# A change to a kernel

A Trainium2 kernel in raw Bass. Each change is traced through the code before it is run; then its result is given, and at the end why.

## The inputs

From the reference program:

~~~python
kernel_name = 'mk_decoder_postln_d4_seqx_r8_01f4f5'
~~~

The reference program's inputs, by name, type and shape:

~~~text
x: float32 [16, 128, 128]
ctx_1024: float32 [16, 128, 128]
mask_BxS2_bk1: bool [16, 128]
mask_BxS2_bk0: bool [16, 128]
L0_attn_Wq: float32 [128, 1024]
L0_attn_bq: float32 [1024]
L0_attn_Wkv: float32 [128, 256]
L0_attn_bkv: float32 [256]
L0_attn_Wo: float32 [1024, 128]
L0_xattn_Wq: float32 [128, 128]
L0_xattn_bq: float32 [128]
L0_xattn_Wk: float32 [128, 128]
L0_xattn_bk: float32 [128]
L0_xattn_Wv: float32 [128, 128]
L0_xattn_bv: float32 [128]
L0_xattn_Wo: float32 [128, 128]
L0_xattn_bo: float32 [128]
L0_ffn_router_w: float32 [8, 128]
L0_ffn_gate_w: float32 [8, 128, 256]
L0_ffn_gate_b: float32 [8, 256]
L0_ffn_up_w: float32 [8, 128, 256]
L0_ffn_up_b: float32 [8, 256]
L0_ffn_down_w: float32 [8, 256, 128]
L0_ffn_down_b: float32 [8, 128]
L1_attn_qkv_w: float32 [128, 384]
L1_attn_qkv_b: float32 [384]
L1_attn_proj_w: float32 [128, 128]
L1_attn_proj_b: float32 [128]
L1_attn_rel_bias: float32 [127, 16]
L1_xattn_Wq: float32 [128, 128]
L1_xattn_bq: float32 [128]
L1_xattn_Wk: float32 [128, 128]
L1_xattn_bk: float32 [128]
L1_xattn_Wv: float32 [128, 128]
L1_xattn_bv: float32 [128]
L1_xattn_Wo: float32 [128, 128]
L1_xattn_bo: float32 [128]
L1_ffn_We: float32 [8, 128, 128]
L1_ffn_be: float32 [8, 128]
L1_ffn_Wg: float32 [128, 8]
L1_ffn_bg: float32 [8]
L2_attn_W_Q: float32 [128, 128]
L2_attn_W_K: float32 [128, 128]
L2_attn_W_V: float32 [128, 128]
L2_attn_W_O: float32 [128, 128]
L2_xattn_Wq: float32 [128, 1024]
L2_xattn_Wkv: float32 [128, 2048]
L2_xattn_Wo: float32 [1024, 128]
L2_xattn_bo: float32 [128]
L2_ffn_w_gate: float32 [384, 128]
L2_ffn_w_up: float32 [384, 128]
L2_ffn_w_down: float32 [128, 384]
L3_attn_Wq: float32 [128, 128]
L3_attn_Wk: float32 [128, 128]
L3_attn_Wv: float32 [128, 128]
L3_attn_Wo: float32 [128, 128]
L3_xattn_g1: float32 [128]
L3_xattn_b1: float32 [128]
L3_xattn_g2: float32 [128]
L3_xattn_b2: float32 [128]
L3_xattn_Wq: float32 [128, 1024]
L3_xattn_Wkv: float32 [128, 2048]
L3_xattn_Wout: float32 [1024, 128]
L3_ffn_ln_gamma: float32 [128]
L3_ffn_ln_beta: float32 [128]
L3_ffn_fc1_q: int32 [128, 512]
L3_ffn_fc1_scales: float32 [1, 512]
L3_ffn_fc1_bias: float32 [512]
L3_ffn_fc2_q: int32 [512, 128]
L3_ffn_fc2_scales: float32 [4, 128]
L3_ffn_fc2_bias: float32 [128]
~~~

## The kernel

This version passes the check below. Parts that the changes do not touch are left out, as marked.

~~~python
from contextlib import ExitStack
import numpy as np
import concourse.bass as bass
from concourse import mybir
F32 = mybir.dt.float32
BF16 = mybir.dt.bfloat16
I32 = mybir.dt.int32
U8 = mybir.dt.uint8
ALU = mybir.AluOpType
ACT = mybir.ActivationFunctionType
AX = mybir.AxisListType
B, S, D = 16, 128, 128
G = 16
# ... lines 14 to 19 left out
PB = 8
PT_RING = 5
WINDOW = 64
# ... lines 23 to 68 left out
REST = {
    "output": {"all": 3, "mqa": 2, "h64c": 1, "down": 5, "lin": 4},
    "stats": {"all": 3, "mqa": 2, "h64c": 1, "lin": 5, "h64m": 4, "down": 5},
    "normalise": {"all": 5, "mqa": 3, "h8": 4, "moe": 7, "h64c": 3, "ffn": 6, "down": 7, "lin": 7},
    "normalise_again": {"all": 6, "mqa": 5, "h8p": 7, "moe": 8, "h64m": 7, "ffn": 4},
    "turn": {"all": 6, "mqa": 5, "h8p": 7, "moe": 10, "h64c": 5, "h64m": 7, "down": 8, "lin": 9},
    "take": {"all": 6, "mqa": 5, "h8p": 7, "moe": 10, "h64c": 5, "h64m": 7, "ffn": 8, "down": 8, "lin": 9},
}
BANKS = {
    "mqa": {"scores": (0, 1, 2), "second": (4,), "values": (5,), "use": (6, 7)},
    "h8": {"scores": (0, 1, 2, 3), "second": (4, 5), "use": (6, 7), "values": (6, 7)},
    "h8p": {"scores": (0, 1, 2, 3), "second": (4, 5), "use": (6, 7), "values": (6, 7)},
    "h8r": {"scores": (0, 1, 2, 3), "second": (4, 5), "use": (6, 7), "values": (6, 7)},
    "moe": {"scores": (0, 1, 2, 3), "second": (4, 5), "use": (6, 7)},
    "lin": {"second": (4, 5), "use": (6, 7)},
    "h64c": {"scores": (0, 1, 2, 3), "second": (4,), "use": (6, 7), "values": (5,)},
    "h64m": {"scores": (0, 1, 2, 3), "second": (4,), "use": (6, 7), "values": (5,)},
    "ffn": {"scores": (0, 1, 2), "second": (3, 4), "use": (5, 6, 7)},
    "down": {"use": (6, 7)},
# ... lines 88 to 93 stand in the diff
    def __init__(self, name, kind, mask=None, ctx=False, bias=False, out_bias=False):
        self.name, self.kind, self.mask, self.ctx, self.bias, self.out_bias = name, kind, mask, ctx, bias, out_bias
LOOP_A = [
    Layer("L0_attn", "mqa", mask="causal"),
    Layer("L0_xattn", "h8", mask="causal", ctx=True, bias=True, out_bias=True),
    Layer("L0_ffn", "moe"),
    Layer("L1_attn", "h8p", mask="relpos", bias=True, out_bias=True),
    Layer("L1_xattn", "h8", ctx=True, bias=True, out_bias=True),
    Layer("L1_ffn", "lin"),
    Layer("L2_attn", "h8r", mask="causal"),
    Layer("L2_xattn", "h64c", ctx=True, out_bias=True),
]
LOOP_C = [
    Layer("L2_ffn", "down"),
    Layer("L3_attn", "h8r", mask="causal"),
    Layer("L3_xattn", "h64m", mask="keys"),
    Layer("L3_ffn", "ffn"),
]
class Plan:
    def __init__(self, layers):
        self.layers = layers
        self.steps = [(L, b) for L in range(len(layers)) for b in range(G)]
        self.before = {s: self.steps.index((L - 1, b)) for s, (L, b) in enumerate(self.steps) if L}
        self.units, self.first, self.last = [], [], []
        for s, (L, b) in enumerate(self.steps):
            self.first.append(len(self.units))
            self.units += [(s, i) for i in range(UNITS[layers[L].kind])]
            self.last.append(len(self.units) - 1)
# ... lines 122 to 126 left out
        self.masks, self.context = {}, {}
        for s, (L, b) in enumerate(self.steps):
            if self.kind(s) == "h64m" or self.kind(s) == "h64c" and b == 0:
                self.masks.setdefault(self.first[s] - 8, []).append(s)
            if self.kind(s) == "h64c":
                self.context.setdefault(self.first[s], []).append(s)
        self.early, self.after = {}, {}
        for s in range(len(self.steps)):
            for name, ahead, eng in EARLY_AHEAD if self.ahead(s) else EARLY[self.kind(s)]:
                made = self.last[self.before[s]] + self.later("take", self.before[s]) if s in self.before else -16
# ... lines 137 to 142 stand in the diff
                if name == "gateT":
                    self.choice.setdefault(at - 2, []).append(s)
            for what in self.rest(s):
                self.after.setdefault(self.last[s] + self.later(what, s), []).append((what, s))
        self.uses, claims = [], []
        for n in self.slots():
            for what, s in self.after.get(n, []):
                if what == "output" and self.kind(s) in PROJECTED or what == "turn":
                    self.uses.append((s, "y", "dve") if what == "output" else (s, "xT", "act"))
                    claims.append(("use", len(self.uses) - 1))
            claims += [("scores", m) for m in self.due["scores"].get(n, [])]
            claims += [("values", m) for m in self.due["values"].get(n, []) if self.closes(m)]
            claims += [("second", m) for m in self.due["second"].get(n, []) if self.kind(self.units[m][0]) != "h64c" or self.closes(m)]
            for s, name, eng in self.early.get(n, []):
                self.uses.append((s, name, eng))
                claims.append(("use", len(self.uses) - 1))
        self.at = {(s, name): u for u, (s, name, _) in enumerate(self.uses)}
        self.bank, self.prior = {}, {}
# ... lines 161 to 176 left out
    def placed(self, stage):
        slots, at, before = {}, -99, -99
        for m, (s, i) in enumerate(self.units):
# ... lines 180 to 182 left out
            now = max(m - LEAD[stage].get(kind, LEAD[stage]["all"]), at, before + 1)
            if stage == "scores" and kind in H8 + ("h64c", "h64m"):
                now = at if i % 2 else max(now, at + 1)
            now = max(now, self.when.get(m, now))
            self.when[m] = now
            slots.setdefault(now, []).append(m)
            at, before = now, at
        return slots
    def closes(self, m):
        s, i = self.units[m]
        return i % 4 == 3 if self.kind(s) in H8 + ("h64m",) else i % 2 == 1 if self.kind(s) == "h64c" else True
    def masked_by_dve(self, s):
# ... lines 195 to 200 stand in the diff
        return sum(self.kind(t) in SOFTMAX for t in range(s)) % n
    def layer(self, s):
        return self.layers[self.steps[s][0]]
    def kind(self, s):
        return self.layer(s).kind
    def next_kind(self, s):
        L = self.steps[s][0] + 1
        return self.layers[L].kind if L < len(self.layers) else None
    def affine_next(self, s):
        return self.next_kind(s) in ("h64m", "ffn")
    def rest(self, s):
        parts = ["output", "stats", "normalise"]
        if self.affine_next(s):
            parts.append("normalise_again")
# ... lines 215 to 234 left out
        return sum(self.kind(s) in STAGES[stage] for s, _ in self.units[:n + 1])
# ... lines 236 to 242 left out
        if self.kind(s) not in TURNED:
# ... lines 244 to 247 left out
def heads_view(ap, n):
    return ap.rearrange("p (n k) -> p n k", n=n)
# ... lines 250 to 257 left out
def quantised_ffn(sb, sem, w, w_in, dram, kept, scope, space, state, ident, neg_half, banks, wide, load_more, cols_of, halves=None):
# ... lines 259 to 265 left out
        return dve.tensor_reduce(to, of, axis=AX.X, op=ALU.max, apply_absolute_value=True)
# ... lines 267 to 308 left out
    CX, KV, stage, kept_halves, stored = halves
# ... lines 310 to 313 left out
    wide_full, wide_taken, fc_ready = sem("wide_full"), sem("wide_taken"), kept["fc_ready"]
# ... lines 315 to 328 left out
    def sync(sp):
        for layer in LOOP_C[1:]:
            sp.dma_start(w[layer.name][:, :], dram[layer.name]).then_inc(w_in[layer.name], 16)
# ... lines 332 to 341 left out
    def vector(dve):
        done = [5]
        def link(op):
            done[0] += 1
            op.then_inc(chain_dve, 1)
            dve.wait_ge(chain_dve, done[0])
        def scale(k):
            if k in BY_ROW:
                dve.wait_ge(top_spread, BY_ROW.index(k) + 1)
                of = top_col
            else:
                dve.wait_ge(max_all, BY_POOL.index(k) + 1)
                of = gmax[:, k:k + 1]
# ... lines 355 to 361 left out
        def row_max(k):
            dve.wait_ge(top_turned, BY_ROW.index(k) + 1)
# ... lines 364 to 451 left out
    def tensor(pe):
# ... lines 453 to 460 left out
        def spread_max(k):
            pe.wait_ge(max_part, k + 1)
            pe.transpose(top_row, pmax[:, k:k + 1], ident).then_inc(top_turned, 1)
            pe.wait_ge(top_ready, BY_ROW.index(k) + 1)
# ... lines 465 to 484 left out
        for u in range(4):
            pe.wait_ge(bank_taken, N_ALL - 6 + u)
            at = cols_of["L3_xattn"][("WqT", "WkT")[u // 2]][0]
# ... lines 488 to 514 left out
    def scalar(act):
        act.activation(warm[:, 0:1], neg_half[:, 0:1], ACT.Sigmoid)
        for u in range(N_W):
            act.wait_ge(bank_full, u + 1)
            act.activation(wt[:, 3 * u:3 * u + 3, :], heads_view(banks[u][:, 0:3 * P], 3), ACT.Copy).then_inc(bank_taken, 1)
        def turned_x(t):
            act.wait_ge(bank_full, x_at[t] + 1)
            act.activation(xqt[:, t * 512:(t + 1) * 512], banks[x_at[t] % 8][:, :], ACT.Copy).then_inc(bank_taken, 1)
        def hidden(k):
            act.wait_ge(bank_full, h_at(k) + 1)
            act.activation(quarter(k), banks[h_at(k) % 8][:, :], ACT.Copy).then_inc(bank_taken, 1)
# ... lines 526 to 550 left out
        for u in range(4):
            act.wait_ge(wide_full, u + 1)
            to = (wide_q, wide_k)[u // 2]
            act.activation(to[:, 4 * (u % 2):4 * (u % 2) + 4, :], heads_view(banks[u][:, :], 4), ACT.Copy, scale=0.125 if u < 2 else 1.0).then_inc(wide_taken, 1)
        act.wait_ge(w_in["L3_xattn"], 16)
        g, e = (w["L3_xattn"][:, c:c + 1] for c in (cols_of["L3_xattn"]["g1"][0], cols_of["L3_xattn"]["b1"][0]))
        for u in range(4, N_WIDE):
            act.wait_ge(wide_full, u + 1)
            act.activation(KV[:, 4 * (u - 4):4 * (u - 4) + 4, 0, :], heads_view(banks[u][:, :], 4), ACT.Identity, scale=g, bias=e).then_inc(wide_taken, 1)
        def halves_taken(low, high):
            for i in range(low, high):
# ... lines 562 to 565 left out
                act.activation(slots[slot_of(m)][:, part_i], half_bank(i)[:, :], ACT.Copy).then_inc(wide_taken, 1)
# ... lines 567 to 585 left out
def decoder_kernel(nc, dram, out, cols):
    ctx = ExitStack()
    with ctx:
# ... lines 589 to 592 left out
        def part(tensor, pack, name):
            a, n = cols[pack][name]
            return tensor[:, a:a + n]
        w_in = {k: sem(f"w_in_{k}") for k in cols}
        body_names = ["x_out",
# ... lines 598 to 601 left out
                      "scores_ready", "negmax_ready", "moved", "exp_done", "rsum_ready", "norm_done",
                      "second_ready", "pt_act", "pt_dve", "values_ready", "out_taken", "sums_taken", "divided",
                      "silu_done", "gate_done", "acc_done", "acc_start", "scaled", "summed",
                      "resid_ready",
# ... lines 606 to 612 stand in the diff
        body_range = range(nums[0], nums[-1] + 1)
        banks = [ctx.enter_context(nc.psum_tensor(f"bank{i}", [P, 512], F32)) for i in range(8)]
        const = sb("const", [P, sum(n for _, n in cols["const"].values())])
        ident = part(const, "const", "ident")
# ... lines 617 to 621 left out
        neg_half = sb("neg_half", [P, G])
        ones = sb("ones", [P, 32])
        kept = {"wq": sb("wq", [P, 9, D]), "wr": sb("wr", [P, 9, D])}
        for name, n in (("bmax", 36), ("bscale", 36), ("binv", 36), ("xmax", B)):
            kept[name] = sb(name, [P, n])
        for name in ("chain", "wq_ready", "state_max", "fc_ready"):
            kept[name] = sem("b_" + name)
# ... lines 629 to 631 left out
        CX = first_pack[:, 0:G * D].rearrange("p (g d) -> p g d", g=G)
# ... lines 633 to 638 left out
        def load_given(sp, name, to):
            of = dram[name][0:1]
            if name == "mask_bk1":
                sp.dma_start(to[:, :], of.rearrange("a (g k) -> k (a g)", k=S), allow_slow_non_contiguous=True).then_inc(given_in[name], 16)
                return
            of = of.rearrange("a n -> (a n)").partition_broadcast(P) if name[:4] == "mask" else of.rearrange("a p n -> p (a n)")
            sp.dma_start(to[:, :, :].rearrange("p a n -> p (a n)"), of).then_inc(given_in[name], 16)
        near_in = sem("near_in")
        keys_in, values_in = ([sem(f"{n}_in{k}") for k in range(2)] for n in ("keys", "values"))
        qkv_in, bias_in, table_in, tables_ready, ones_ready = (sem(n) for n in ("qkv_in", "bias_in", "table_in", "tables_ready", "ones_ready"))
        def load_first(sp, w, given, near):
            first = LOOP_A[0].name
# ... lines 651 to 655 left out
            sp.dma_start(w[first][:, 0:a + n], dram[first][:, 0:a + n]).then_inc(qkv_in, 16)
            sp.dma_start(w[first][:, o:z + m], dram[first][:, o:z + m]).then_inc(bias_in, 16)
            sp.dma_start(const[:, e:], dram["const"][:, e:]).then_inc(table_in, 16)
            sp.dma_start(const[:, 0:e], dram["const"][:, 0:e]).then_inc(w_in["const"], 16)
            sp.dma_start(w[first][:, a + n:o], dram[first][:, a + n:o]).then_inc(w_in[first], 16)
# ... lines 661 to 664 left out
            for layer in LOOP_A[1:]:
                if layer.kind == "h64c":
                    a, n = cols[layer.name]["Wo"]
                    sp.dma_start(w[layer.name][:, a + n:], dram[layer.name][:, a + n:]).then_inc(w_in[layer.name], 16)
                    sp.dma_start(w[layer.name][:, 0:a], dram[layer.name][:, 0:a]).then_inc(w_in[layer.name], 16)
                    to, of = (x[:, a:a + n].rearrange("p (u c d) -> p u c d", u=2, c=4) for x in (w[layer.name], dram[layer.name]))
                    for j in range(4):
                        for odd in range(2):
                            for t in range(2):
                                sp.dma_start(to[32 * j:32 * j + 32, :, 2 * odd + t, :], of[64 * odd + 32 * t:64 * odd + 32 * t + 32, :, j, :]).then_inc(w_in[layer.name], 16)
                elif layer.kind == "h8p":
                    a, n = cols[layer.name]["relpos"]
                    sp.dma_start(w[layer.name][:, :], dram[layer.name][:, 0:a]).then_inc(w_in[layer.name], 16)
                    of = dram[layer.name][:, a:a + n].rearrange("p (h k) -> p h k", k=S)
                    for half in range(2):
                        rows = slice(WINDOW * half, WINDOW * half + WINDOW)
                        sp.dma_start(near[rows, :, :], of[rows, :, rows]).then_inc(near_in, 16)
                else:
                    sp.dma_start(w[layer.name][:, :], dram[layer.name]).then_inc(w_in[layer.name], 16)
# ... lines 684 to 686 left out
            sp.dma_start(kept["wq"][:, :, :].rearrange("p c d -> p (c d)"), dram["L2_ffn"]).then_inc(w_in["L2_ffn"], 16)
        def make_tables(dve, w, qpe, kpe, pair_pick):
# ... lines 689 to 695 left out
            for half in range(2):
                rows = slice(WINDOW * half, WINDOW * half + WINDOW)
# ... lines 698 to 701 left out
        def run_loop(tag, plan, w, scope, last_loop, given, ffn, down=None, space=None, wide_q=None, wide_k=None, halves=None):
# ... lines 703 to 718 left out
            if last_loop:
                KV, stage, kept_halves, stored = halves
                H = stage[:, 0, :].rearrange("p (a j k) -> p a j k", a=PB, j=2)
                V64 = space[:, 0:4096].rearrange("p (a o d) -> p a o d", a=2, o=2)
# ... lines 723 to 731 left out
            else:
                st6c = sb(tag + "st6c", [P, G, 6], scope=scope)
                mvc = sb(tag + "mvc", [P, G, 2], scope=scope)
                vec = sb(tag + "vec", [P, G], scope=scope)
                rstdc = sb(tag + "rstdc", [P, G], scope=scope)
                qpe = sb("qpe", [P, 8, S], scope=scope)
                kpe = sb("kpe", [P, S], scope=scope)
                Qs = sb(tag + "qs", [P, 2, 8, S], scope=scope)
                inv = sb(tag + "inv", [P, 2, 2, S], scope=scope)
                ends = sb(tag + "ends", [P, 4096], scope=scope)
                K64 = ends[:, 0:2048].rearrange("p (a c k) -> p a c k", a=2, c=8)
                V64 = ends[:, 2048:4096].rearrange("p (a o d) -> p a o d", a=2, o=1)
# ... lines 744 to 747 left out
                near = sb(tag + "near", [P, 16, WINDOW], scope=scope)
# ... lines 749 to 757 left out
                beat = sb(tag + "beat", [P, 2, NE, 2, NE], scope=scope)
                rank = sb(tag + "rank", [P, G, NE], scope=scope)
                pick = sb(tag + "pick", [P, G, NE], scope=scope)
# ... lines 761 to 766 stand in the diff
                gate_wide = sb(tag + "gate_wide", [P, 2, P], scope=scope)
            kinds = [layer.kind for layer in plan.layers]
            pieces = {plan.first[kinds.index("h64c") * G + 4 + 2 * k]: k for k in range(5)} if not last_loop else {}
            names = [plan.layers[L].name for L, _ in plan.steps]
            def used(eng, s, name):
                u = plan.at[s, name]
# ... lines 773 to 794 left out
            def wide(kind):
                return 4 * WINDOW if kind == "h8p" else 512
            def loaded(s):
                return 16 * sum(plan.ahead(t) and plan.ring(t, 2) == plan.ring(s, 2) for t in range(s + 1))
# ... lines 799 to 804 stand in the diff
                wait_once(eng, w_in["const"], 16)
            def weights(eng, s):
                wait_once(eng, w_in[names[s]], 18 * 16 if plan.kind(s) == "h64c" else 16)
            def W(s, name):
                return part(w[names[s]], names[s], name)
            def routed(s):
                return sum(plan.kind(t) in ("moe", "lin") for t in range(s + 1))
            def bank_of(what, k):
                return banks[plan.bank[what, k]]
# ... lines 814 to 841 left out
            def probs_free(eng, n):
                before = [m for m in range(n - PB, -1, -PB) if plan.unit(m)[2] in SOFTMAX][:1]
                for m in before:
                    if plan.unit(m)[2] == "h64c":
                        m += not plan.closes(m)
                        wait_once(eng, sems["values_ready"], plan.count("values", m))
# ... lines 848 to 852 left out
            with nc.Block() as block:
                @block.sync
                def _(sp):
                    if not last_loop:
                        load_first(sp, w, given, near)
                    else:
                        ffn["sync"](sp)
                        for s in range(len(plan.steps)):
                            if plan.ahead(s):
                                m, r = plan.steps[s][1] - (G - AHEAD), plan.ring(s, 2)
                                sp.wait_ge(stored[slot_of(m)], stored_by(m + 1, slot_of(m)))
                                sp.wait_ge(sems["scores_ready"], plan.count("scores", plan.last[s - 2]))
                                sp.dma_start(KX[:, r, 0, :, :].rearrange("p c k -> p (c k)"), kept_halves[m][:, 0:1024]).then_inc(keys_in[r], 16)
                                sp.wait_ge(sems["values_ready"], plan.count("values", plan.last[s - 2]))
                                sp.dma_start(V64[:, r, 0, :], kept_halves[m][:, 1024:2048]).then_inc(values_in[r], 16)
                        for b in range(G):
                            sp.wait_ge(sems["x_ready"], (len(plan.layers) - 1) * G + b + 1)
# ... lines 870 to 872 left out
                def _(pe):
                    def open_use(s, name):
                        bank_free("use", plan.at[s, name])
                        return bank_of("use", plan.at[s, name])
                    def project(s, name):
                        kind, b = plan.kind(s), plan.steps[s][1]
                        bank = open_use(s, name)
                        if kind == "mqa":
# ... lines 881 to 887 stand in the diff
                            kv = CT
                            wait_once(pe, given_in["ctxT"], 16)
                        xt = XT[:, b, :]
# ... lines 891 to 920 left out
                        elif kind == "h64c":
                            half = int(name[1])
# ... lines 923 to 947 left out
                    def scores(n):
# ... lines 949 to 955 left out
                        if kind == "h64m":
# ... lines 957 to 962 left out
                            bank_free("scores", n + 1)
                            for j in range(2):
                                for odd in range(2):
                                    rows = slice(64 * odd, 64 * odd + 64)
                                    mm = pe.matmul(heads_view(bank_of("scores", n + odd)[:, j * 256:(j + 1) * 256], 2), Q64[rows, plan.ring(s, 2), i + j, :],
                                                   KX[rows, plan.ring(s, 2), :, i + j, :], start=True, stop=True)
# ... lines 969 to 971 left out
                        if kind == "h64c":
                            after_reader(pe, s, f"q{i // 2}")
                            after_reader(pe, s, f"k{i // 2}")
                            bank_free("scores", n + 1)
                            for j in range(4):
# ... lines 977 to 983 stand in the diff
                            return
                        if i == 0:
                            if kind in SOFTMAX:
# ... lines 987 to 995 left out
                            if kind == "ffn":
                                if b == 0:
                                    weights(pe, s)
                                    wait_once(pe, kept["fc_ready"], 3)
# ... lines 1000 to 1065 left out
                    def values(n):
                        s, i, kind, b = plan.unit(n)
                        if kind == "h64c":
                            if plan.closes(n):
# ... lines 1070 to 1072 left out
                                for odd in range(2):
                                    for j in range(4):
                                        mm = pe.matmul(bank_of("second", n)[32 * j:32 * j + 32, odd * S:(odd + 1) * S], ones[:, :], Pb[:, (n - 1 + odd) % PB, j * S:(j + 1) * S],
                                                       start=True, stop=True)
                                mm.then_inc(sems["second_ready"], 1)
                                after_reader(pe, s, f"v{i // 2}")
                                bank_free("values", n)
                                for odd in range(2):
                                    for t in range(2):
# ... lines 1082 to 1088 stand in the diff
                        if not plan.closes(n):
                            return
                        stage = plan.copier(n)
                        if kind == "h64m":
# ... lines 1093 to 1122 left out
                        else:
                            for u in range(2):
                                for j in range(2):
                                    for c in range(2):
                                        for odd in range(2):
                                            at = 2 * u + j
# ... lines 1129 to 1178 left out
                def _(act):
                    def take(s, name):
# ... lines 1181 to 1191 left out
                        elif name == "gateT":
                            wait_once(act, ones_ready, 1)
                            op = act.activation(gatewT[0:NE, b % 2, :], bank[0:NE, 0:P], ACT.Copy)
                        elif kind == "h64m" and name[0] == "k":
                            i = int(name[1])
                            if plan.ahead(s):
                                op = act.activation(KX[:, plan.ring(s, 2), 1, 4 * i:4 * i + 4, :], heads_view(bank[:, :], 4), ACT.Copy)
                            else:
                                op = act.activation(KX[:, plan.ring(s, 2), :, 2 * i:2 * i + 2, :].rearrange("p o c k -> p c o k"), bank[:, :].rearrange("p (c o k) -> p c o k", c=2, o=2), ACT.Copy)
                        elif kind == "h64m" and name[0] == "q":
                            i = int(name[1])
                            op = act.activation(Q64[:, plan.ring(s, 2), 4 * i:4 * i + 4, :], heads_view(bank[:, :], 4), ACT.Copy)
                        elif name[0] == "q":
                            half = int(name[1])
# ... lines 1206 to 1212 stand in the diff
                        else:
                            to = plan.next_kind(s)
                            if to == "h64m":
# ... lines 1216 to 1224 left out
                            else:
                                op = act.activation(XT[:, b, :], bank[:, 0:S], ACT.Copy)
                        op.then_inc(sems["proj_by_act"], 1)
                    def front(n):
# ... lines 1229 to 1246 left out
                        elif kind == "moe":
                            if i == 0 and b == 0:
                                weights(act, s)
                            act.wait_ge(sems["scores_ready"], plan.count("scores", n))
# ... lines 1251 to 1256 left out
                        elif kind == "ffn":
                            act.wait_ge(sems["scores_ready"], plan.count("scores", n))
# ... lines 1259 to 1263 left out
                    def turned(n):
# ... lines 1265 to 1273 left out
                        if plan.copier(n) == "pt_act":
                            act.wait_ge(sems["second_ready"], plan.count("second", n))
                            m = plan.count("second", n) - 1
                            act.activation(PT[:, n % PT_RING, 0:wide(kind)], bank_of("second", n)[:, 0:wide(kind)], ACT.Copy).then_inc(sems["pt_act"], 1)
                    def outs(n):
# ... lines 1279 to 1282 left out
                        act.wait_ge(sems["values_ready"], plan.count("values", n))
# ... lines 1284 to 1315 left out
                def _(dve):
                    chain = [0]
                    def link(op):
                        chain[0] += 1
                        op.then_inc(sems["chain_dve"], 1)
                        dve.wait_ge(sems["chain_dve"], chain[0])
                    def take(s, name):
# ... lines 1323 to 1326 left out
                        if kind == "mqa" and name != "kv":
                            half = int(name[1])
# ... lines 1329 to 1399 left out
                    def front(n):
# ... lines 1401 to 1404 left out
                        if kind in STAGES["negmax"]:
                            heads = 2 if kind == "h64m" else 4
                            dve.wait_ge(sems["scores_ready"], plan.count("scores", n))
                            of = heads_view(bank[:, :], heads)
                            if kind in STAGES["moved"]:
                                of = heads_view(Pb[:, n % PB, 0:wide(kind)], heads)
# ... lines 1411 to 1413 left out
                                else:
                                    wait_once(dve, sems["keymask_ready"], attended(s, "h64m") + 1)
                                    add = over(key_mask[:, b % MASK_RING, :, :].rearrange("p a k -> p (a k)"), heads)
                                dve.tensor_tensor(of, heads_view(bank[:, 0:wide(kind)], heads), add, ALU.add).then_inc(sems["moved"], 1)
# ... lines 1418 to 1424 left out
                            dve.tensor_reduce(negmax[:, n % PB, 0:heads], of, axis=AX.X, op=ALU.max, negate=True).then_inc(sems["negmax_ready"], 1)
                        elif kind == "h64c":
                            wait_once(dve, sems["keymask_ready"], 1)
                            dve.wait_ge(sems["scores_ready"], plan.count("scores", n))
# ... lines 1429 to 1436 left out
                    def divide(n):
                        s, i, kind, b = plan.unit(n)
                        if kind == "h64c" and plan.closes(n):
                            k = plan.count("divided", n)
                            dve.wait_ge(sems["second_ready"], plan.count("second", n))
                            dve.reciprocal(inv[:, k % 2, :, :], heads_view(bank_of("second", n)[:, 0:2 * S], 2)).then_inc(sems["sums_taken"], 1)
                            dve.wait_ge(sems["sums_taken"], k)
                            dve.wait_ge(sems["values_ready"], plan.count("values", n))
# ... lines 1445 to 1453 left out
                    def back(n):
                        s, i, kind, b = plan.unit(n)
                        if plan.copier(n) == "pt_dve":
                            m = plan.count("second", n) - 1
                            dve.wait_ge(sems["second_ready"], m + 1)
                            dve.tensor_copy(PT[:, n % PT_RING, 0:wide(kind)], bank_of("second", n)[:, 0:wide(kind)]).then_inc(sems["pt_dve"], 1)
# ... lines 1460 to 1483 left out
                    def add_and_stats(s):
                        b, kind = plan.steps[s][1], plan.kind(s)
                        if kind in PROJECTED:
                            u = plan.at[s, "y"]
                            if plan.layer(s).out_bias:
                                dve.wait_ge(sems["resid_ready"], 1 + sum(plan.layer(t).out_bias for t in range(s)))
# ... lines 1490 to 1492 left out
                            dve.tensor_tensor(R[:, b % R_RING, :], bank_of("use", u)[:, 0:D], R[:, b % R_RING, :] if plan.layer(s).out_bias else X[:, b, :], ALU.add).then_inc(sems["proj_by_dve"], 1)
# ... lines 1494 to 1502 left out
                    def normalise(s):
                        b = plan.steps[s][1]
                        dve.wait_ge(sems["rstd_ready"], s + 1)
                        dve.tensor_scalar(X[:, b, :], R[:, b % R_RING, :], mv[:, b, 0:1], rstd[:, b:b + 1], ALU.subtract, ALU.mult).then_inc(sems["x_ready"], 1)
                        if plan.affine_next(s):
                            dve.wait_ge(sems["x_ready"], s + 1)
                            link(dve.bn_stats(st6b[:, b, :], X[:, b, :]))
                            link(dve.bn_aggr(mv2[:, b, :], st6b[:, b, :]))
                            dve.tensor_scalar(ve2[:, b:b + 1], mv2[:, b, 1:2], EPS, None, ALU.add).then_inc(sems["stat2_ready"], 1)
                    def normalise_again(s):
                        b = plan.steps[s][1]
                        dve.wait_ge(sems["rstd2_ready"], 1 + sum(plan.affine_next(t) for t in range(s)))
                        dve.tensor_scalar(LH[:, b % R_RING, :], X[:, b, :], mv2[:, b, 0:1], rstd2[:, b:b + 1], ALU.subtract, ALU.mult).then_inc(sems["norm2_ready"], 1)
                    def context_stats(s):
                        b = plan.steps[s][1]
                        wait_once(dve, given_in["ctx"], 16)
# ... lines 1519 to 1528 stand in the diff
                        make_tables(dve, w, qpe, kpe, pair_pick)
# ... lines 1530 to 1537 stand in the diff
                            choose(s)
                        for what, s in plan.after.get(n, []):
                            if what == "stats":
                                add_and_stats(s)
                            if what == "normalise":
                                normalise(s)
                                if not last_loop and plan.next_kind(s) is None:
                                    ffn["state_max"](dve, plan.steps[s][1], sems["x_ready"], s + 1)
# ... lines 1546 to 1561 left out
                def _(pool):
                    chain = [0]
                    def link(op):
                        chain[0] += 1
                        op.then_inc(sems["chain_pool"], 1)
                        pool.wait_ge(sems["chain_pool"], chain[0])
# ... lines 1568 to 1580 left out
                    def start_sum(s):
# ... lines 1582 to 1584 left out
                        wait_once(pool, kept["fc_ready"], 3)
                        link(pool.tensor_tensor(R[:, b % R_RING, :], X[:, b, :], half_b2[:, :], ALU.add))
                        pool.tensor_tensor(R[:, b % R_RING, :], R[:, b % R_RING, :], X[:, b, :], ALU.add).then_inc(sems["acc_start"], 1)
                    def probabilities(n):
                        s, i, kind, b = plan.unit(n)
                        if kind in SOFTMAX:
                            heads = 2 if kind == "h64m" else 4
                            pool.wait_ge(sems["rsum_ready"], plan.count("norm", n))
                            p = heads_view(Pb[:, n % PB, 0:wide(kind)], heads)
                            pool.tensor_tensor(p, p, along(rinv[:, n % PB, 0:heads], wide(kind) // heads), ALU.mult).then_inc(sems["norm_done"], 1)
                    def expert_sum(m):
# ... lines 1596 to 1598 left out
                        link(pool.tensor_tensor(t[:, 0:2, :], t[:, 0:2, :], t[:, 2:4, :], ALU.add))
                        link(pool.tensor_tensor(t[:, 0, :], t[:, 0, :], t[:, 1, :], ALU.add))
                        after_reader(pool, s, "biases")
                        pool.tensor_tensor(R[:, b % R_RING, :], R[:, b % R_RING, :], t[:, 0, :], ALU.add).then_inc(sems["summed"], 1)
# ... lines 1603 to 1609 stand in the diff
                            if b >= MASK_RING:
                                wait_once(pool, sems["moved"], plan.count("moved", plan.last[s - MASK_RING]))
                            pool.wait_ge(given_in["mask_bk0"], 16)
                            op = pool.tensor_scalar(key_mask[:, b % MASK_RING, 0, :], mask_u8[:, b, :], -NEG, NEG, ALU.mult, ALU.add)
# ... lines 1614 to 1617 left out
                    if not last_loop:
                        pool.memset(neg_half[:, :], -0.5)
# ... lines 1620 to 1627 left out
                    for n in plan.slots():
                        for s in plan.context.get(n, []):
                            context_rstd(s)
                        for what, s in plan.after.get(n, []):
                            b = plan.steps[s][1]
                            if what == "stats":
                                pool.wait_ge(sems["var_ready"], s + 1)
                                pool.tensor_tensor(rstd[:, b:b + 1], ve[:, b:b + 1], neg_half[:, 0:1], ALU.pow).then_inc(sems["rstd_ready"], 1)
                            if what == "normalise" and plan.affine_next(s):
                                pool.wait_ge(sems["stat2_ready"], 1 + sum(plan.affine_next(t) for t in range(s)))
                                pool.tensor_tensor(rstd2[:, b:b + 1], ve2[:, b:b + 1], neg_half[:, 0:1], ALU.pow).then_inc(sems["rstd2_ready"], 1)
# ... lines 1639 to 1654 left out
        with ExitStack() as scope:
# ... lines 1656 to 1660 left out
            ffn = quantised_ffn(sb, sem, w, w_in, dram, kept, scope, None, X, ident, neg_half, banks, None, None, cols)
            run_loop("a_", Plan(LOOP_A), w, scope, False, given, ffn)
        with ExitStack() as scope:
# ... lines 1664 to 1679 left out
            KV = sb("kv", [P, G, 2, S], scope=scope)
            kept_halves = nc.dram_tensor("kept_halves", (AHEAD, P, 2048), F32)
            stored = [sem(f"stored{k}") for k in range(4)]
            with ExitStack() as own:
                ffn = quantised_ffn(sb, sem, w, w_in, dram, kept, own, space, X, ident, neg_half, banks,
                                    (wide_q, wide_k, fc1, fc2, fc1_q, fc2_q, half_b2, q_in), load_context, cols, (CX, KV, stage, kept_halves, stored))
            run_loop("c_", Plan(LOOP_C), w, scope, True, given, ffn, ffn["down"], space, wide_q, wide_k, (KV, stage, kept_halves, stored))
def rope_tables():
# ... lines 1688 to 1695 left out
    rows = lambda a: np.tile(a.astype(f), (16, 1))
# ... lines 1697 to 1753 left out
def kernel(**inputs):
# ... lines 1755 to 1758 left out
    arrays, cols = {}, {}
    for name, parts in packs.items():
        cols[name], at = {}, 0
# ... lines 1762 to 1777 left out
    for name, a in arrays.items():
        dram[name] = nc.dram_tensor("in_" + name, a.shape, mybir.dt.from_np(a.dtype), kind="ExternalInput").ap()
# ... lines 1780 to 1784 left out
~~~

## The check

Each version is built for the chip and then run in the instruction-level simulator with its race detector on. The run must end, and the outputs must be finite and agree with the reference within bounds. A version can fail by a data race, a semaphore race, a deadlock, NaN or inf, wrong values, a read of memory that it has not written, or a refusal by the build. The simulator fills memory that was never written with NaN and refuses most reads of bytes that still belong to an earlier tile.

## Change 1, to the kernel above

~~~diff
--- before.py
+++ after.py
@@ -88,6 +88,9 @@
 }
 AHEAD = 10
 EARLY_AHEAD = [("q0", 11, "act"), ("k0", 9, "dve"), ("q1", 7, "dve"), ("k1", 5, "act"), ("v2", 3, "dve"), ("v3", 1, "act")]
+KEPT = 4
+KEPT_FROM = 0
+KEPT_JOBS = ("k0", "k1", "v0", "v1")
 MASKED_BY_DVE = ("L0_attn",)
 PT_ACT = {"h8": (3,), "h8p": (3,), "h8r": (1, 2, 3)}
 class Layer:
@@ -137,6 +140,8 @@
                 if name in ("gateT", "biases"):
                     made += 2 + (name == "biases")
                 at = max(self.first[s] - ahead, made)
+                if self.kept(s) and name in KEPT_JOBS:
+                    at = self.made_in_linear(s, name)
                 self.early.setdefault(at, []).append((s, name, eng))
                 if name == "qk":
                     self.spread.setdefault(at, []).append(s)
@@ -195,6 +200,11 @@
         return self.layer(s).mask == "causal" and self.layer(s).name in MASKED_BY_DVE
     def ahead(self, s):
         return self.kind(s) == "h64m" and self.steps[s][1] >= G - AHEAD
+    def kept(self, s):
+        return self.kind(s) == "h64c" and self.steps[s][1] < KEPT
+    def made_in_linear(self, s, name):
+        L = [layer.kind for layer in self.layers].index("lin")
+        return self.first[self.steps.index((L, KEPT_FROM + 4 * self.steps[s][1] + KEPT_JOBS.index(name)))] + 0
     def later(self, what, s):
         return REST[what].get(self.kind(s), REST[what]["all"]) + (self.affine_next(s) and what in ("turn", "take"))
     def ring(self, s, n):
@@ -606,7 +616,7 @@
                       "logits_ready", "route_exp", "route_ready",
                       "var_ready", "rstd_ready", "x_ready", "stat2_ready", "rstd2_ready", "norm2_ready",
                       "chain_dve", "chain_pool", "keymask_ready",
-                      "ctx_stats", "ctx_rstd", "ctx_norm"]
+                      "ctx_stats", "ctx_norm"]
         sems = {n: sem("body_" + n) for n in body_names}
         nums = sorted(x.num for x in sems.values())
         assert nums == list(range(nums[0], nums[-1] + 1))
@@ -761,6 +771,12 @@
                 scaled_ring = ends[:, 0:1024].rearrange("p (a j d) -> p a j d", a=2, j=4)
                 pair_ring = ends[:, 1024:2048].rearrange("p (a j d) -> p a j d", a=2, j=4)
                 wsum = sb(tag + "wsum", [P, G], scope=scope)
+                a = cols["L0_ffn"]["gate_w"][0]
+                kept_context = []
+                for k in range(3):
+                    of = w["L0_ffn"][:, a + 2048 * k:a + 2048 * k + 2048]
+                    kept_context.append((of[:, 0:1024].rearrange("p (c k) -> p c k", c=8), of[:, 1024:2048]))
+                kept_context.append((qpe[:, :, :], near[:, :, :].rearrange("p a k -> p (a k)")))
                 winv = sb(tag + "winv", [P, G], scope=scope)
                 gatew = sb(tag + "gatew", [P, G, NE], scope=scope)
                 gatewT = sb(tag + "gatew_t", [P, 2, S], scope=scope)
@@ -799,6 +815,12 @@
             def stage_free(eng):
                 for k in range(2, 4):
                     wait_once(eng, stored[k], stored_by(AHEAD, k))
+            def context_keys(s):
+                if plan.kept(s):
+                    return kept_context[plan.steps[s][1]][0]
+                return K64[:, plan.ring(s, 2), :, :]
+            def context_values(s):
+                return kept_context[plan.steps[s][1]][1] if plan.kept(s) else V64[:, plan.ring(s, 2), 0, :]
             def attended(s, kind):
                 return sum(plan.kind(t) == kind for t in range(s))
             def constants_in(eng):
@@ -881,7 +903,7 @@
                             wait_once(pe, qkv_in, 16)
                         elif b == 0:
                             weights(pe, s)
-                        if name not in ("gateT", "biases") and kind != "h64m":
+                        if name not in ("gateT", "biases") and kind != "h64m" and not (plan.kept(s) and name in KEPT_JOBS):
                             state_t_ready(pe, s)
                         kv = XT
                         if plan.layer(s).ctx and name != "q0" and name != "q1":
@@ -977,7 +999,7 @@
                                 c = 2 * i + j
                                 for odd in range(2):
                                     rows = slice(64 * odd, 64 * odd + 64)
-                                    mm = pe.matmul(bank_of("scores", n + odd)[:, j * S:(j + 1) * S], K64[rows, plan.ring(s, 2), c, :], Qs[rows, plan.ring(s, 2), c, :],
+                                    mm = pe.matmul(bank_of("scores", n + odd)[:, j * S:(j + 1) * S], context_keys(s)[rows, c, :], Qs[rows, plan.ring(s, 2), c, :],
                                                    start=True, stop=True)
                                     if j == 3:
                                         mm.then_inc(sems["scores_ready"], 1)
@@ -1082,7 +1104,7 @@
                                         for j in range(4):
                                             d = 64 * (4 * (i - 1) + 2 * j + odd) + 32 * t
                                             c = 2 * odd + t
-                                            mm = pe.matmul(bank_of("values", n)[32 * j:32 * j + 32, c * S:(c + 1) * S], V64[:, plan.ring(s, 2), 0, d:d + 32],
+                                            mm = pe.matmul(bank_of("values", n)[32 * j:32 * j + 32, c * S:(c + 1) * S], context_values(s)[:, d:d + 32],
                                                            Pb[:, (n - 1 + odd) % PB, j * S:(j + 1) * S], start=True, stop=True)
                                 mm.then_inc(sems["values_ready"], 1)
                             return
@@ -1206,7 +1228,10 @@
                             op = act.activation(Qs[:, plan.ring(s, 2), 4 * half:4 * half + 4, :], heads_view(bank[:, :], 4), ACT.Copy, scale=0.125)
                         elif kind == "h64c" and name[0] == "k":
                             half = int(name[1])
-                            op = act.activation(K64[:, plan.ring(s, 2), 4 * half:4 * half + 4, :], heads_view(bank[:, :], 4), ACT.Copy)
+                            op = act.activation(context_keys(s)[:, 4 * half:4 * half + 4, :], heads_view(bank[:, :], 4), ACT.Copy)
+                        elif kind == "h64c" and name[0] == "v":
+                            half = int(name[1])
+                            op = act.activation(context_values(s)[:, half * 512:(half + 1) * 512], bank[:, :], ACT.Copy)
                         elif name[0] == "v":
                             i = int(name[1])
                             op = act.activation(V64[:, plan.ring(s, 2), i // 2, (i % 2) * 512:(i % 2 + 1) * 512], bank[:, :], ACT.Copy)
@@ -1519,10 +1544,6 @@
                         link(dve.bn_stats(st6c[:, b, :], CX[:, b, :]))
                         link(dve.bn_aggr(mvc[:, b, :], st6c[:, b, :]))
                         dve.tensor_scalar(vec[:, b:b + 1], mvc[:, b, 1:2], EPS, None, ALU.add).then_inc(sems["ctx_stats"], 1)
-                    def normalise_context(s):
-                        b = plan.steps[s][1]
-                        dve.wait_ge(sems["ctx_rstd"], b + 1)
-                        dve.tensor_scalar(CX[:, b, :], CX[:, b, :], mvc[:, b, 0:1], rstdc[:, b:b + 1], ALU.subtract, ALU.mult).then_inc(sems["ctx_norm"], 1)
                     if last_loop:
                         ffn["vector"](dve)
                     else:
@@ -1530,8 +1551,6 @@
                     for n in plan.slots():
                         if n in pieces:
                             ffn["weights"](dve, pieces[n])
-                        for s in plan.context.get(n - 1, []):
-                            normalise_context(s)
                         for s in plan.context.get(n, []):
                             context_stats(s)
                         for s in plan.choice.get(n - 1, []):
@@ -1603,7 +1622,8 @@
                     def context_rstd(s):
                         b = plan.steps[s][1]
                         pool.wait_ge(sems["ctx_stats"], b + 1)
-                        pool.tensor_tensor(rstdc[:, b:b + 1], vec[:, b:b + 1], neg_half[:, 0:1], ALU.pow).then_inc(sems["ctx_rstd"], 1)
+                        link(pool.tensor_tensor(rstdc[:, b:b + 1], vec[:, b:b + 1], neg_half[:, 0:1], ALU.pow))
+                        pool.tensor_scalar(CX[:, b, :], CX[:, b, :], mvc[:, b, 0:1], rstdc[:, b:b + 1], ALU.subtract, ALU.mult).then_inc(sems["ctx_norm"], 1)
                     def mask(s):
                         b = plan.steps[s][1]
                         if plan.kind(s) == "h64m":
~~~

### Trace

1. The hunks, in order.
 - Constants: `KEPT = 4`, `KEPT_FROM = 0`, `KEPT_JOBS` (k0, k1, v0, v1).
 - Plan: kept jobs of the first four `h64c` steps get a new slot `at`.
 - Plan: `kept` and `made_in_linear` are added.
 - `body_names` loses `ctx_rstd`.
 - `run_loop`: `kept_context`, four pairs of views: three over `w["L0_ffn"]`, one over `qpe` and `near`.
 - `context_keys`, `context_values`: select a kept pair or the ring `K64`/`V64`.
 - PE `project`: no `state_t_ready` for kept jobs.
 - PE scores and values of `h64c` read through the selectors.
 - ACT `take`: k writes through the selector; a new v branch.
 - DVE: `normalise_context` and its call at `n - 1` removed.
 - Pool `context_rstd`: `pow` is linked, then a `tensor_scalar` writes `CX` and increments `ctx_norm`.

2. Slots of the kept jobs. `LOOP_A` puts `lin` at L=5 and `h64c` at L=7. For b=0, `4 * b + KEPT_JOBS.index(name)` gives lin steps 0, 1, 2, 3; for b=1, 4..7; for b=2, 8..11; for b=3, 12..15. The last is step (5, 15), so every `self.steps.index` call finds its pair. `kept` uses `self.kind(s) == "h64c"`, absent from `LOOP_C`, so the missing "lin" is never looked up there. The index is safe.

3. Are inputs present at lin time? k and v project the context: `kv = CT` with `wait_once(pe, given_in["ctxT"], 16)`, and `L2_xattn` has `ctx=True`. The weights are waited on by `elif b == 0: weights(pe, s)`. The first kept job is b=0, k0, at lin step 0, so this wait precedes those of b=1..3. The total is 18 DMAs: two plain ones plus 4*2*2 = 16, matching `18 * 16`. Only the state-dependent wait is skipped, and only for names in `KEPT_JOBS`; q0 and q1 keep it. `XT[:, b, :]` is merely a view for k and v. This closes.

4. Shapes. One w pair is 2048 columns: 1024 viewed as `p (c k)` with c=8, k=128, and 1024 flat. `take` k writes `[:, 4 * half:4 * half + 4, :]`, half 0 and 1, covering c=0..7. Scores read `[rows, c, :]` for c = 2*i + j. ACT v writes 0:512 and 512:1024. Values read `d:d + 32`, with d = 64*(4*(i-1)+2*j+odd)+32*t; the largest, i=3, j=3, odd=1, t=1, is 64*15+32 = 992, ending at 1024. `qpe` is 8*128 = 1024 and `near` 16*64 = 1024. Start partitions are unchanged. Whether `gate_w` spans 6144 columns is set in omitted packing; any overrun within the pack would touch only L0_ffn's own parts.

5. Is `w["L0_ffn"]` still live when ACT writes it? Its layer is L=2, and writes start in slots of L=5. ACT writes only after the matmul that filled the bank. PE issues that matmul after all moe matmuls, and the Trainium skill's TensorE page states that MATMULs start and complete in program order. ACT and DVE readers of the moe biases feed the residual, which L=3 and L=4 state depends on. The load was complete before moe ran: `wait_ge` through `weights` at 16. No later layer names `L0_ffn`. This closes.

6. Are `qpe` and `near` dead at lin steps 12..15? `near` is filled for `h8p` (L=3). Its window addition precedes the softmax of that layer, which L=4 and L=5 depend on. `qpe` could be feared as a rotary table for `h8r` at L=6. The last loop also runs an `h8r` layer, and `sb("qpe"...)` is allocated only in the `else` branch, so `h8r` does not need it. `make_tables` writes it before the slots start. The suspicion closes on the printed allocation, though the reader itself is omitted.

7. Write before read. Scores call `after_reader(pe, s, f"k{i // 2}")`, and values `after_reader(pe, s, f"v{i // 2}")`. Both resolve through `plan.at[s, name]`, which is rebuilt from the moved slots: `self.uses` is filled while walking `self.early`. The waited count thus follows the job to its new place. The kept write is earlier than the old one, and no two kept steps share a buffer: b=0..3 map to distinct pairs.

8. Unkept steps on the ring. Step b=4 writes ring slot 0, formerly last used by b=2. b=2 no longer uses it, so the hazard is weaker. `K64` also lies on `ends`, with `scaled_ring` and `pair_ring` over columns 0:2048. Previously b=0 wrote there after lin; now b=4 is first, later still. No new overlap arises.

9. Could ACT block on a ring-free wait? If the omitted start of `take` waited for the scores of s-2, b=2 at lin step 8 would wait for scores of b=0, far ahead, and stop. Lines 1181 to 1191 are left out. A printed structure makes such a wait unnecessary for PE-fed writes: the projection follows old reads on the in-order PE. This remains a risk, not a finding.

10. The engine of the jobs. ACT already had an `h64c` k branch and a general v branch writing `V64[:, ring, i // 2, ...]`, which for i=0,1 is the `h64c` layout. The new branch precedes it and covers only `h64c`. `EARLY["h64c"]` is omitted, so whether DVE takes any of these jobs is not printed.

11. Banks. Both kinds use (6, 7) for "use", and a claim is appended in slot order for each job: `claims.append(("use", len(self.uses) - 1))`. lin steps have no "values" claims. Each lin step receives exactly one extra job, so a slot gains one claim. In the list for a slot, lin and `h8r` entries come before the `h64c` entry because s rises; PE and the taking engine walk the same list. Per-engine counts therefore stay aligned.

12. Context normalisation. DVE: two linked ops write `mvc`, then `vec` increments `ctx_stats`. Pool waits `ctx_stats` >= b+1 (1 for b=0, 8 for b=7, 16 for b=15), so `mvc` and `vec` are complete and `bn_stats` has finished reading `CX`. `link` on `pow` increments `chain_pool` and waits, so `rstdc` is landed before the `tensor_scalar`; the skill's GPSIMD page warns that consecutive Pool instructions are no barrier, and here each core also reads its own partitions. The two pointer scalars are both fp32, in SBUF, and no PSUM operand appears.

13. Was the DVE call carrying anything else? Its wait on `ctx_rstd` and its increment of `ctx_norm` are the only sync. `ctx_norm` still receives one increment per b, 16 in all, from a single engine in order. `ctx_rstd` has no printed user left. A same-DVE reader of `CX` within loop A would lose program order, but the printed readers are only `bn_stats` on the same b, before `ctx_stats`. The body range assertion holds, since names are allocated consecutively.

14. Deadlock through Pool? Pool waits on DVE's slot-n `context_stats`, as it did before; the added op waits on Pool's own chain. DVE loses a wait. Nothing circular is added.

15. Weighing. No printed line shows a fault. The riskiest new access is ACT's write into `w["L0_ffn"]`, `qpe` and `near`, closed for `w["L0_ffn"]` by the bank wait behind in-order PE matmuls, for `qpe` and `near` by step 6, and by `after_reader` on the read side. The residual risks are an unseen ring wait in `take`, giving a hang, and an unseen DVE take of a kept job, giving wrong values. The forecast is a pass.

Verdict before the run: it passes the check (chance of passing: 73 in 100).

### Result

The version passed the check. It also gave the right result on a Trainium2 chip.

## Why change 1 passed

A near version failed with a data race:

~~~text
RaceCondition: Single-core race (core 0)
READ(w_L2_xattn) without proper synchronization with prior op WRITE(w_L2_xattn) that updates w_in_L2_xattn to 32, but this READ only waited on w_in_L2_xattn >= 0. The prior op is SDMA packets on HWDGE queue of SP (qSPDynamicHW) engines 0,1,2,3,4,5,6,7,8,9,10,11,12,13,14,15 (#19 on engine 0).
Prior Instruction I-71 :  SP DMACopy out=[dt.float32@w_L2_xattn_set:[[4224, 128], [1, 3072]]] in=[dt.float32@in_L2_xattn_set:[[4224, 128], [1, 3072]]] queue=qSPDynamicHW mode=Copy oob_is_err=True cce_op=AluOpType.bypass single_packet=False ant_dge_precooked=True  update:S[w_in_L2_xattn]+=16
[cut]
~~~

From that version to this one (the hunks that bear on the fault; 5 others are left out):

~~~diff
--- before.py
+++ after.py
@@ -91,6 +91,4 @@
 KEPT = 4
 KEPT_FROM = 0
-KEPT_VALUES = 6
-KEPT_SLOT = 1
 KEPT_JOBS = ("k0", "k1", "v0", "v1")
 MASKED_BY_DVE = ("L0_attn",)
@@ -143,6 +141,6 @@
                     made += 2 + (name == "biases")
                 at = max(self.first[s] - ahead, made)
-                if self.made_before(s, name):
-                    at = self.made_at(s, name)
+                if self.kept(s) and name in KEPT_JOBS:
+                    at = self.made_in_linear(s, name)
                 self.early.setdefault(at, []).append((s, name, eng))
                 if name == "qk":
@@ -205,13 +203,7 @@
     def kept(self, s):
         return self.kind(s) == "h64c" and self.steps[s][1] < KEPT
-    def made_before(self, s, name):
-        b = self.steps[s][1]
-        return self.kind(s) == "h64c" and (name in KEPT_JOBS and b < KEPT or name[0] == "v" and b < KEPT_VALUES)
-    def made_at(self, s, name):
-        b = self.steps[s][1]
+    def made_in_linear(self, s, name):
         L = [layer.kind for layer in self.layers].index("lin")
-        if b >= KEPT:
-            return self.first[self.steps.index((L - 1, 3 + 6 * (b - KEPT) + 3 * int(name[1])))] + KEPT_SLOT
-        return self.first[self.steps.index((L, KEPT_FROM + 4 * b + KEPT_JOBS.index(name)))] + 0
+        return self.first[self.steps.index((L, KEPT_FROM + 4 * self.steps[s][1] + KEPT_JOBS.index(name)))] + 0
     def later(self, what, s):
         return REST[what].get(self.kind(s), REST[what]["all"]) + (self.affine_next(s) and what in ("turn", "take"))
~~~

The easiest break is the weight wait. On PE only `elif b == 0: weights(pe, s)` waits for `w_in["L2_xattn"]`, needing `18 * 16` = 288 from 2 + 16 DMAs. Every job of another b relies on a b=0 job coming first on PE.

`made_in_linear` keeps that true. b=0's k0 goes to lin step 0 (L=5), and the kept jobs of b=1, 2, 3 go to steps 4..7, 8..11 and 12..15. Unkept jobs come later still. PE has therefore waited for 288 before any other read of these weights.

The near version also moved v0 and v1 of b=4 and b=5, through `(L - 1, 3 + 6 * (b - KEPT) + 3 * int(name[1]))`. That gives L=4 steps 3, 6, 9 and 12, all before lin step 0. The first user of `w_L2_xattn` was then b=4, which skips `weights`. The message agrees: the READ waited on `w_in_L2_xattn >= 0` while the DMA raising it to 32 was unordered. The part shown names no reader; PE's projection of b=4's v0, the earliest of the moved jobs, is the likely one. The rule comes from the message and the code: a read needs a wait that covers the load.

The Pool move also holds. `ctx_stats` covers DVE's writes and its read of `CX`, and `link` waits for `rstdc` before the `tensor_scalar`.

The trace in hindsight. The forecast was right. Step 3 decided it: it found the wait behind b == 0, placed b=0's k0 first, and counted 2 + 16 = 18 loads. It did not go on to the unkept jobs of b=4 and later, which need the same wait. Steps 4, 6, 9, 10 and 13 rested partly on left-out lines: the width of `gate_w`, the reader of `qpe`, the head of `take`, `EARLY["h64c"]`, and further readers of `CX`. The pass shows no hang, race or wrong value from them in the simulator. The separate right result on the chip shows only that this run came out right there.

To carry over. When a plan moves jobs earlier and the weight wait is tied to one index such as `b == 0`, list all jobs using those weights in their new issue order and check that the waiting job still comes first.
